# A change to a kernel

A Trainium2 kernel in Tile for eight cores. Each change is traced through the code before it is run; then its result is given, and at the end why.

## The inputs

From the reference program:

~~~python
kernel_name = 'mk_xattn_ffn_d1_seqx_r4_1f0990'
~~~

The reference program's inputs, by name, type and shape, before any split over the cores:

~~~text
x: bfloat16 [16, 256, 512]
ctx_2048: bfloat16 [16, 256, 512]
L0_xattn_Wq: bfloat16 [512, 512]
L0_xattn_bq: bfloat16 [512]
L0_xattn_Wk: bfloat16 [512, 512]
L0_xattn_bk: bfloat16 [512]
L0_xattn_Wv: bfloat16 [512, 512]
L0_xattn_bv: bfloat16 [512]
L0_xattn_Wo: bfloat16 [512, 512]
L0_xattn_bo: bfloat16 [512]
L0_ffn_gate_weight: bfloat16 [8, 512]
L0_ffn_gate_up_weights: bfloat16 [8, 704, 512]
L0_ffn_down_weights: bfloat16 [8, 512, 352]
L0_ffn_shared_gate_up: bfloat16 [1408, 512]
L0_ffn_shared_down: bfloat16 [512, 704]
~~~

## The kernel

This version passes the check below.

~~~python
import concourse.bass as bass
import concourse.tile as tile
from concourse import mybir
from concourse.masks import make_identity
BF = mybir.dt.bfloat16
F32 = mybir.dt.float32
U32 = mybir.dt.uint32
ALU = mybir.AluOpType
ACTF = mybir.ActivationFunctionType
AX = mybir.AxisListType
R8 = ("core_a", "core_b", "hbm")
GROUPS = [list(range(8))]
NEG = -1.0e30
CAP = 128
NS = 8 * CAP
def input_shard_spec():
    return {
        "x": (R8, None, None),
        "ctx_2048": (R8, None, None),
        "L0_ffn_gate_up_weights": (R8, None, None),
        "L0_ffn_down_weights": (R8, None, None),
        "L0_ffn_shared_gate_up": (R8, None),
        "L0_ffn_shared_down": (R8, None),
    }
def kernel(tc, ins, outs):
    nc = tc.nc
    out = outs[0]
    D = 512
    x_d = ins["x"][:, :, :].rearrange("a s d -> (a s) d").rearrange("(t p) d -> p t d", p=128)
    c_d = ins["ctx_2048"][:, :, :].rearrange("a s d -> (a s) d").rearrange("(t p) d -> p t d", p=128)
    xs = [nc.dram_tensor("xs_scratch%d" % b, [NS, D], BF) for b in range(2)]
    ys = [nc.dram_tensor("ys_scratch%d" % b, [NS, D], BF) for b in range(2)]
    from contextlib import ExitStack
    with ExitStack() as es:
        const = es.enter_context(tc.sbuf_pool(name="const", bufs=1))
        wts = es.enter_context(tc.sbuf_pool(name="wts", bufs=1))
        sml = es.enter_context(tc.sbuf_pool(name="sml", bufs=2))
        psp = es.enter_context(tc.psum_pool(name="ps", bufs=2))
        work_cm = tc.sbuf_pool(name="work", bufs=2)
        work = work_cm.__enter__()
        early_cm = tc.sbuf_pool(name="early", bufs=1)
        early = early_cm.__enter__()
        big_cm = tc.psum_pool(name="psbig", bufs=1)
        bigp = big_cm.__enter__()
        ident = const.tile([128, 128], BF, name="ident")
        make_identity(nc, ident[:])
        ctx_sb = wts.tile([128, 4, D], BF, name="ctx_sb", tag="cx")
        x_sb = wts.tile([128, 4, D], BF, name="x_sb", tag="xx")
        wn = {n: early.tile([128, 4, D], BF, name="wn_" + n, tag="wn", bufs=3) for n in "kqvo"}
        dn_w = early.tile([128, 4, D], BF, name="dn_n", tag="wn", bufs=3)
        dn_n = dn_w[:].rearrange("p a b -> p (a b)")[:, 0:4 * 352].rearrange("p (c f) -> p c f", c=4)
        wsrc = {n: ins["L0_xattn_W" + n][:, :].rearrange("(c p) d -> p c d", p=128) for n in "kvqo"}
        gu_n = wts.tile([128, 6, D], BF, name="gu_n", tag="gs")
        sgu_n = early.tile([128, 2, D], BF, name="sgu_n")
        sd_n = early.tile([64, 704], BF, name="sd_n")
        gw_n = early.tile([8, D], BF, name="gw_n")
        brow = early.tile([128, 3, D], BF, name="brow")
        bo_bc = early.tile([128, D], BF, name="bo_bc")
        nc.vector.memset(brow[:], 0.0)
        sgu_src = ins["L0_ffn_shared_gate_up"]
        gu_src = ins["L0_ffn_gate_up_weights"]
        nc.sync.dma_start(out=ctx_sb[:, 0:2], in_=c_d[:, 0:2])
        nc.scalar.dma_start(out=wn["k"][:], in_=wsrc["k"])
        nc.sync.dma_start(out=x_sb[:, 0:2], in_=x_d[:, 0:2])
        nc.scalar.dma_start(out=wn["q"][:], in_=wsrc["q"])
        for i, n in enumerate("kvq"):
            nc.sync.dma_start(out=brow[0:1, i, :], in_=ins["L0_xattn_b" + n][:].rearrange("(o d) -> o d", o=1))
        nc.sync.dma_start(out=wn["v"][:], in_=wsrc["v"])
        nc.sync.dma_start(out=ctx_sb[:, 2:4], in_=c_d[:, 2:4])
        nc.sync.dma_start(out=x_sb[:, 2:4], in_=x_d[:, 2:4])
        nc.sync.dma_start(out=sgu_n[:, 0, :], in_=sgu_src[0:128, :])
        nc.sync.dma_start(out=sgu_n[0:48, 1, :], in_=sgu_src[128:176, :])
        nc.sync.dma_start(out=gu_n[:, 0:5, :], in_=gu_src[0, 0:640, :].rearrange("(c p) d -> p c d", p=128))
        nc.sync.dma_start(out=gu_n[0:64, 5, :], in_=gu_src[0, 640:704, :])
        nc.sync.dma_start(out=bo_bc[:], in_=ins["L0_xattn_bo"][:].rearrange("(o d) -> o d", o=1).to_broadcast([128, D]))
        nc.sync.dma_start(out=sd_n[:], in_=ins["L0_ffn_shared_down"][:, :])
        nc.sync.dma_start(out=gw_n[:], in_=ins["L0_ffn_gate_weight"][:, :])
        nc.sync.dma_start(out=wn["o"][:], in_=wsrc["o"])
        nc.sync.dma_start(out=dn_n, in_=ins["L0_ffn_down_weights"][0, :, :].rearrange("(c p) f -> p c f", p=128))
        ones = const.tile([128, 128], BF, name="ones")
        nc.vector.memset(ones[:], 1.0)
        mhalf = const.tile([128, 2], F32, name="mhalf")
        nc.vector.memset(mhalf[:], -0.5)
        sel = const.tile([128, 4, 2, 16], BF, name="sel")
        nc.vector.memset(sel[:], 0.0)
        nc.gpsimd.affine_select(out=sel[:], in_=sel[:], pattern=[[0, 4], [-1, 2], [0, 16]],
                                compare_op=ALU.not_equal, fill=1.0, base=0, channel_multiplier=1)
        mneg = const.tile([128, 8, 2, 16], BF, name="mneg")
        nc.vector.memset(mneg[:], NEG)
        nc.gpsimd.affine_select(out=mneg[:], in_=mneg[:], pattern=[[0, 8], [-1, 2], [0, 16]],
                                compare_op=ALU.not_equal, fill=0.0, base=0, channel_multiplier=1)
        zrow = early.tile([128, D], BF, name="zrow")
        nc.vector.memset(zrow[:], 0.0)
        econst = const.tile([128, 2, 8], F32, name="econst")
        nc.vector.memset(econst[:], 2.718281828459045)
        upper = const.tile([128, 128], BF, name="upper")
        iota8 = const.tile([128, 8], F32, name="iota8")
        ebase = const.tile([128, 8], F32, name="ebase")
        def late_consts():
            nc.gpsimd.affine_select(out=upper[:], in_=ones[:], pattern=[[1, 128]],
                                    compare_op=ALU.is_gt, fill=0.0, base=0, channel_multiplier=-1)
            nc.gpsimd.iota(iota8[:], pattern=[[1, 8]], base=0, channel_multiplier=0, allow_small_or_imprecise_dtypes=True)
            nc.gpsimd.iota(ebase[:], pattern=[[CAP, 8]], base=0, channel_multiplier=0, allow_small_or_imprecise_dtypes=True)
        flip = [0]
        def evac(o, i):
            flip[0] ^= 1
            if flip[0]:
                nc.vector.tensor_copy(o, i)
            else:
                nc.scalar.copy(o, i)
        def ln_stats(src, nm):
            st = sml.tile([128, 2, 6], F32, name="st" + nm)
            mv = sml.tile([128, 2, 2], F32, name="mv" + nm)
            rs = sml.tile([128, 2], F32, name="rs" + nm)
            for t in range(2):
                nc.vector.bn_stats(st[:, t], src[:, t])
            for t in range(2):
                nc.vector.bn_aggr(mv[:, t], st[:, t])
            nc.vector.tensor_scalar(out=rs[:], in0=mv[:, :, 1], scalar1=1e-5, scalar2=None, op0=ALU.add)
            nc.gpsimd.tensor_tensor(out=rs[:], in0=rs[:], in1=mhalf[:], op=ALU.pow)
            return mv, rs
        def ln_norm(dst, src, mr):
            mv, rs = mr
            for t in range(2):
                nc.vector.tensor_scalar(out=dst[:, t], in0=src[:, t], scalar1=mv[:, t, 0:1], scalar2=rs[:, t:t + 1],
                                        op0=ALU.subtract, op1=ALU.mult)
        def tok_T(src, dst, b):
            tp = psp.tile([128, 4, 2, 128], BF, name="tp", tag="tp")
            for t in range(2):
                for c in range(4):
                    nc.tensor.transpose(tp[:, c, t, :], src[:, t, c * 128:(c + 1) * 128], ident[:])
            return tp
        def w_T(src, dst, act=False):
            for c2 in range(2):
                tp = psp.tile([128, 2, 4, 128], BF, name="tp", tag="tp")
                for c in range(2):
                    for r in range(4):
                        nc.tensor.transpose(tp[:, c, r, :], src[:, r, (c2 * 2 + c) * 128:(c2 * 2 + c + 1) * 128], ident[:])
                (nc.vector.tensor_copy if c2 and not act else nc.scalar.copy)(dst[:, c2 * 2:c2 * 2 + 2, :], tp[:].rearrange("p c r k -> p c (r k)"))
        ctxT = early.tile([128, 4, D], BF, name="ctxT")
        ctxV = {}
        wT = {n: early.tile([128, 4, D], BF, name="wT_" + n, tag="wT", bufs=3) for n in "kqvo"}
        xnT = early.tile([128, 4, D], BF, name="xnT")
        KT = early.tile([128, 4, D], BF, name="KT")
        QT = early.tile([128, 4, D], BF, name="QT")
        V2 = early.tile([128, 4, D], BF, name="V2")
        x1 = wts.tile([128, 4, D], F32, name="x1")
        xn = early.tile([128, 4, D], BF, name="xn")
        def project(n, lhs, bias_idx):
            p = psp.tile([128, D], F32, name="mm", tag="mm")
            for c in range(4):
                nc.tensor.matmul(p[:], lhsT=lhs(c), rhs=wT[n][:, c, :], start=(c == 0), stop=(c == 3 and bias_idx is None))
            if bias_idx is not None:
                nc.tensor.matmul(p[:], lhsT=ones[:], rhs=brow[:, bias_idx, :], start=False, stop=True)
            return p
        def do_K(t):
            p = project("k", lambda c: ctxT[:, c, t * 128:(t + 1) * 128], 0)
            s = work.tile([128, D], BF, name="k_sb", tag="pj", bufs=3)
            nc.scalar.copy(s[:], p[:])
            nc.vector.transpose(KT[:, t, :].rearrange("p (q h) -> p h q", h=16), s[:])
        def do_Q(t):
            p = project("q", lambda c: xnT[:, c, t * 128:(t + 1) * 128], 2)
            s = work.tile([128, D], BF, name="q_sb", tag="pj", bufs=3)
            nc.scalar.copy(s[:], p[:])
            nc.vector.transpose(QT[:, t, :].rearrange("p (q h) -> p h q", h=16), s[:])
        def do_V(t):
            return do_V2(t, do_V1(t))
        def do_V1(t):
            p = project("v", lambda c: ctxV[t // 2][:, c, (t % 2) * 128:(t % 2 + 1) * 128], 1)
            s = work.tile([128, D], BF, name="v_sb", tag="vsb", bufs=2)
            nc.scalar.copy(s[:], p[:])
            return s
        def do_V2(t, s):
            vt = work.tile([128, D], BF, name="vt", tag="pj", bufs=3)
            nc.vector.transpose(vt[:], s[:])
            nc.vector.transpose(V2[:, t, :], vt[:].rearrange("p (g b s) -> p b s g", g=16, s=2))
        def ctx_T(b):
            tp = tok_T(ctx_sb[:, 2 * b:2 * b + 2], None, b)
            nc.vector.tensor_copy(ctxT[:, :, b * 256:(b + 1) * 256], tp[:].rearrange("p c t k -> p c (t k)"))
            ctxV[b] = early.tile([128, 4, 256], BF, name="ctxV", tag="ctxV", bufs=2)
            for t in range(2):
                nc.scalar.copy(ctxV[b][:, :, t * 128:(t + 1) * 128].rearrange("p c (g j e) -> p c g j e", j=4, g=4),
                               tp[:, :, t, :].rearrange("p c (j g e) -> p c g j e", j=4, g=4))
        def xn_T(b):
            tp = tok_T(xn[:, 2 * b:2 * b + 2], None, b)
            nc.scalar.copy(xnT[:, :, b * 256:(b + 1) * 256], tp[:].rearrange("p c t k -> p c (t k)"))
        S = bigp.tile([128, 4, 2, 256], F32, name="big", tag="big", bufs=1)
        def scores(b):
            for j in range(4):
                nc.tensor.matmul(S[:, j, b, :], lhsT=sel[:].rearrange("p c s h -> p (c s h)"),
                                 rhs=mneg[:].rearrange("p b s g -> p (b s g)"), start=True, stop=False, skip_group_check=True)
            for tt in range(2):
                t = b * 2 + tt
                for i in range(4):
                    for c in range(4):
                        for j in range(4):
                            o = (8 * c + 2 * i) * 16
                            nc.tensor.matmul(S[32 * c:32 * c + 32, j, b, tt * 128 + i * 32: tt * 128 + i * 32 + 32],
                                             lhsT=QT[32 * j:32 * j + 32, t, o:o + 32], rhs=KT[32 * j:32 * j + 32, t, o:o + 32],
                                             start=False, stop=True, skip_group_check=True,
                                             tile_position=(32 * j, 32 * c))
        def softmax_a(b):
            Sv = S[:, :, b, :].rearrange("p j (b k) -> p j b k", k=32)
            mx = sml.tile([128, 4, 8], F32, name="mx")
            nc.vector.tensor_reduce(out=mx[:], in_=Sv, axis=AX.X, op=ALU.max)
            nc.vector.tensor_tensor(out=Sv, in0=Sv, in1=mx[:].unsqueeze(3).to_broadcast([128, 4, 8, 32]), op=ALU.subtract)
            ex = work.tile([128, 4, 8, 32], BF, name="ex", bufs=2)
            nc.scalar.activation(ex[:], Sv, ACTF.Exp)
            return ex
        def softmax_b(ex):
            sm = sml.tile([128, 4, 8], F32, name="sm")
            nc.vector.tensor_reduce(out=sm[:], in_=ex[:], axis=AX.X, op=ALU.add)
            nc.vector.reciprocal(sm[:], sm[:])
            nc.vector.tensor_tensor(out=ex[:], in0=ex[:], in1=sm[:].unsqueeze(3).to_broadcast([128, 4, 8, 32]), op=ALU.mult)
        def softmax_c(ex):
            wt_ = work.tile([128, 4, 8, 32], BF, name="wgtT", bufs=1)
            nc.vector.transpose(wt_[:].rearrange("p j b k -> p (j b k)"), ex[:].rearrange("p j b k -> p (j b k)"))
            return wt_
        def av(b, wt_):
            for tt in range(2):
                t = b * 2 + tt
                v2 = V2[:, t, :].rearrange("p (b d) -> p b d", d=32)
                for i in range(4):
                    for j in range(4):
                        for c in range(4):
                            ov = S[32 * j:32 * j + 32, c, b, tt * 128:(tt + 1) * 128].rearrange("p (h e) -> p e h", h=16)
                            nc.tensor.matmul(ov[:, 2 * i:2 * i + 2, :],
                                             lhsT=v2[32 * c:32 * c + 32, j * 4 + i, :],
                                             rhs=wt_[32 * c:32 * c + 32, j, tt * 4 + i, :],
                                             start=True, stop=True, skip_group_check=True,
                                             tile_position=(32 * c, 32 * j))
            osb = work.tile([128, 2, 16, 4, 8], BF, name="osb", bufs=1)
            at = work.tile([128, 2, D], BF, name="at", bufs=1)
            for tt in range(2):
                nc.scalar.copy(osb[:, tt].rearrange("p h c e -> p c h e"),
                                   S[:, :, b, tt * 128:(tt + 1) * 128].rearrange("p c (h e) -> p c h e", h=16))
                nc.vector.transpose(at[:, tt], osb[:, tt].rearrange("p h c e -> p (h c e)"))
            return at
        def at_T(b, at):
            tp = psp.tile([128, 4, 2, 128], BF, name="tp", tag="tp")
            for t in range(2):
                for c in range(4):
                    nc.tensor.transpose(tp[:, c, t, :], at[:, t, c * 128:(c + 1) * 128], ident[:])
            atT = work.tile([128, 4, 2, 128], BF, name="atT", bufs=1)
            nc.scalar.copy(atT[:], tp[:])
            return atT
        def o_proj(b, atT):
            for t in range(2):
                p = project("o", lambda c: atT[:, c, t, :], None)
                nc.vector.tensor_tensor(out=x1[:, 2 * b + t, :], in0=p[:], in1=x1[:, 2 * b + t, :], op=ALU.add)
            return ln_stats(x1[:, 2 * b:2 * b + 2, :], "b")
        def o_norm(b, mr):
            ln_norm(h2[:, 2 * b:2 * b + 2, :], x1[:, 2 * b:2 * b + 2, :], mr)
        def h2_T(b):
            tp = psp.tile([128, 4, 2, 128], BF, name="tp", tag="tp")
            for t in range(2):
                for c in range(4):
                    nc.tensor.transpose(tp[:, c, t, :], h2[:, 2 * b + t, c * 128:(c + 1) * 128], ident[:])
            nc.scalar.copy(h2T[:, :, b * 256:(b + 1) * 256], tp[:].rearrange("p c t k -> p c (t k)"))
        guT = early.tile([128, 4, 704], BF, name="guT")
        dnT = early.tile([128, 3, D], BF, name="dnT")
        sguT = early.tile([128, 4, 176], BF, name="sguT")
        sdT = early.tile([128, 6, 64], BF, name="sdT")
        nc.vector.memset(dnT[0:32, 2, :], 0.0)
        nc.vector.memset(sdT[0:64, 5, :], 0.0)
        gwT = wts.tile([128, 4, 8], BF, name="gwT")
        a_gu = wts.tile([128, 8, 4 * 704], BF, name="a_gu")
        a_dn = wts.tile([128, 8, 3 * D], BF, name="a_dn")
        a_sgu = wts.tile([128, 4, 1408], BF, name="a_sgu")
        a_sd = wts.tile([128, 8, 6 * 64], BF, name="a_sd")
        def sgu_T():
            tp = psp.tile([128, 4, 176], BF, name="tp", tag="tp")
            for c in range(4):
                nc.tensor.transpose(tp[:, c, 0:128], sgu_n[:, 0, c * 128:(c + 1) * 128], ident[:])
                nc.tensor.transpose(tp[:, c, 128:176], sgu_n[0:48, 1, c * 128:(c + 1) * 128], ident[0:48, 0:48])
            evac(sguT[:], tp[:])
        def gu_T():
            for c in range(4):
                tp = psp.tile([128, 704], BF, name="tp", tag="tp")
                for r in range(6):
                    pr = 128 if r < 5 else 64
                    nc.tensor.transpose(tp[:, r * 128:r * 128 + pr], gu_n[0:pr, r, c * 128:(c + 1) * 128], ident[0:pr, 0:pr])
                nc.scalar.copy(guT[:, c, :], tp[:])
        def dn_T():
            tp = psp.tile([128, 6, 64], BF, name="tp", tag="tp")
            for f in range(6):
                f0 = f * 128 if f < 5 else 576
                nc.tensor.transpose(tp[:, f, :], sd_n[:, f0:f0 + 128], ident[0:64, 0:64])
            nc.scalar.copy(sdT[:, 0:5, :], tp[:, 0:5, :])
            nc.scalar.copy(sdT[64:128, 5, :], tp[64:128, 5, :])
            for f, f0 in enumerate((0, 128, 224)):
                tp = psp.tile([128, 4, 128], BF, name="tp", tag="tp")
                for c in range(4):
                    nc.tensor.transpose(tp[:, c, :], dn_n[:, c, f0:f0 + 128], ident[:])
                tpv = tp[:].rearrange("p c k -> p (c k)")
                if f < 2:
                    nc.scalar.copy(dnT[:, f, :], tpv)
                else:
                    nc.scalar.copy(dnT[32:64, f, :], tpv[32:64])
                    nc.scalar.copy(dnT[64:128, f, :], tpv[64:128])
            tp = psp.tile([128, 4, 8], BF, name="tp", tag="tp")
            for c in range(4):
                nc.tensor.transpose(tp[:, c, :], gw_n[:, c * 128:(c + 1) * 128], ident[0:8, 0:8])
            nc.scalar.copy(gwT[:], tp[:])
        Mall = wts.tile([128, 4, 8], BF, name="Mall")
        idx_s = wts.tile([128, 8], U32, name="idx_s")
        idx_g = wts.tile([128, 8], U32, name="idx_g")
        wgt2 = wts.tile([128, 4, 2], F32, name="wgt2")
        lgs = wts.tile([128, 4, 8], F32, name="lgs")
        m8s = wts.tile([128, 4, 8], F32, name="m8s")
        okm = wts.tile([128, 4, 2], F32, name="okm")
        ohall = wts.tile([128, 4, 2, 8], F32, name="ohall")
        nmax = wts.tile([1, 2], F32, name="nmax")
        nmaxu = wts.tile([1, 1], U32, name="nmaxu")
        cntu = wts.tile([1, 2, 8], U32, name="cntu")
        last_dve = {}
        scat = [[], []]
        SYNC = mybir.DependencyInfo(mybir.DependencyClass.Sync, mybir.DependencyReason.DATA)
        def gating(b):
            ts_ = (2 * b, 2 * b + 1)
            lp = psp.tile([128, 2, 8], F32, name="mm", tag="mm")
            for k, t in enumerate(ts_):
                for c in range(4):
                    nc.tensor.matmul(lp[:, k, :], lhsT=h2T[:, c, t * 128:(t + 1) * 128], rhs=gwT[:, c, :], start=(c == 0), stop=(c == 3))
            lg = lgs[:, 2 * b:2 * b + 2, :]
            nc.vector.tensor_copy(lg, lp[:])
            ix = sml.tile([128, 2, 8], U32, name="ix")
            for k, t in enumerate(ts_):
                nc.vector.max(m8s[:, t, :], lgs[:, t, :])
            for k, t in enumerate(ts_):
                nc.vector.max_index(ix[:, k, :], m8s[:, t, :], lgs[:, t, :])
            ixf = sml.tile([128, 2, 2], F32, name="ixf")
            nc.vector.tensor_copy(ixf[:], ix[:, :, 0:2])
            oh = ohall[:, 2 * b:2 * b + 2]
            nc.vector.tensor_tensor(out=oh, in0=iota8[:].unsqueeze(1).unsqueeze(1).to_broadcast([128, 2, 2, 8]),
                                    in1=ixf[:].unsqueeze(3).to_broadcast([128, 2, 2, 8]), op=ALU.is_equal)
            nc.vector.tensor_tensor(out=Mall[:, 2 * b:2 * b + 2, :], in0=oh[:, :, 0, :], in1=oh[:, :, 1, :], op=ALU.add)
            return ixf
        def gating2(b, ixf):
            ts_ = (2 * b, 2 * b + 1)
            oh = ohall[:, 2 * b:2 * b + 2]
            rp = psp.tile([128, 3, 8], F32, name="mm", tag="mm")
            nc.tensor.matmul(rp[:, 0, :], lhsT=upper[:], rhs=Mall[:, 2 * b, :], start=True, stop=True)
            nc.tensor.matmul(rp[:, 1, :], lhsT=ones[:], rhs=Mall[:, 2 * b, :], start=True, stop=False)
            nc.tensor.matmul(rp[:, 1, :], lhsT=upper[:], rhs=Mall[:, 2 * b + 1, :], start=False, stop=True)
            nc.tensor.matmul(rp[:, 2, :], lhsT=ones[:], rhs=Mall[:, 2 * b, :], start=True, stop=False)
            nc.tensor.matmul(rp[:, 2, :], lhsT=ones[:], rhs=Mall[:, 2 * b + 1, :], start=False, stop=True)
            rk = sml.tile([128, 2, 8], F32, name="rk")
            nc.vector.tensor_tensor(out=rk[:], in0=rp[:, 0:2], in1=ebase[:].unsqueeze(1).to_broadcast([128, 2, 8]), op=ALU.add)
            cnt = sml.tile([1, 8], F32, name="cnt")
            nc.scalar.copy(cnt[:], rp[0:1, 2, :])
            pr = sml.tile([128, 2, 2, 8], F32, name="pr")
            nc.vector.tensor_tensor(out=pr[:], in0=oh, in1=rk[:].unsqueeze(2).to_broadcast([128, 2, 2, 8]), op=ALU.mult)
            sl = sml.tile([128, 2, 2], F32, name="sl")
            nc.vector.tensor_reduce(out=sl[:], in_=pr[:], axis=AX.X, op=ALU.add)
            r_ = sml.tile([128, 2, 2], F32, name="r_")
            nc.vector.scalar_tensor_tensor(out=r_[:], in0=ixf[:], scalar=-float(CAP), in1=sl[:], op0=ALU.mult, op1=ALU.add)
            ok = okm[:, 2 * b:2 * b + 2, :]
            nc.vector.tensor_scalar(out=ok, in0=r_[:], scalar1=float(CAP), scalar2=None, op0=ALU.is_lt)
            nc.vector.tensor_tensor(out=idx_g[:, 4 * b:4 * b + 4].rearrange("p (k a) -> p k a", a=2), in0=sl[:], in1=ok, op=ALU.mult)
            ov = sml.tile([128, 2, 2], F32, name="ov")
            nc.vector.tensor_scalar(out=ov[:], in0=r_[:], scalar1=float(CAP), scalar2=100000.0, op0=ALU.is_ge, op1=ALU.mult)
            nc.vector.tensor_tensor(out=idx_s[:, 4 * b:4 * b + 4].rearrange("p (k a) -> p k a", a=2), in0=sl[:], in1=ov[:], op=ALU.add)
            for k, t in enumerate(ts_):
                for a in range(2):
                    col = 2 * t + a
                    sc = nc.gpsimd.indirect_dma_start(out=xs[b][:, :], out_offset=bass.IndirectOffsetOnAxis(ap=idx_s[:, col:col + 1], axis=0),
                                                      in_=h2[:, t, :], in_offset=None, bounds_check=NS - 1, oob_is_err=False)
                    tc.add_manual_dep(sc.ins, zf[b].ins.name, SYNC, reason="zero rows first")
                    for p_ in scat[b]:
                        tc.declare_no_dep(sc.ins, p_.ins, reason="slots are distinct rows")
                    scat[b].append(sc)
            nc.vector.tensor_scalar(out=cntu[:, b, :], in0=cnt[:], scalar1=16.0, scalar2=float(CAP), op0=ALU.max, op1=ALU.min)
            nc.vector.tensor_reduce(out=nmax[:, b:b + 1], in_=cnt[:], axis=AX.X, op=ALU.max)
            if b == 1:
                nc.vector.tensor_tensor(out=nmaxu[:], in0=nmax[:, 0:1], in1=nmax[:, 1:2], op=ALU.max)
        def gate_w(b):
            ts2 = slice(2 * b, 2 * b + 2)
            wr = choice_weights(b)
            nc.vector.tensor_tensor(out=wgt2[:, ts2], in0=wr[:], in1=okm[:, ts2], op=ALU.mult)
        def choice_weights(b):
            ts2 = slice(2 * b, 2 * b + 2)
            ee = sml.tile([128, 2, 8], F32, name="ee")
            es_ = sml.tile([128, 2], F32, name="es")
            wr = sml.tile([128, 2, 2], F32, name="wr")
            nc.vector.tensor_tensor(out=ee[:], in0=m8s[:, ts2], in1=m8s[:, ts2, 0:1].to_broadcast([128, 2, 8]), op=ALU.subtract)
            nc.gpsimd.tensor_tensor(out=ee[:], in0=econst[:], in1=ee[:], op=ALU.pow)
            nc.vector.tensor_reduce(out=es_[:], in_=ee[:], axis=AX.X, op=ALU.add)
            nc.vector.reciprocal(es_[:], es_[:])
            nc.vector.tensor_tensor(out=wr[:], in0=ee[:, :, 0:2], in1=es_[:].unsqueeze(2).to_broadcast([128, 2, 2]), op=ALU.mult)
            return wr
        def overflow(b):
            ts2 = slice(2 * b, 2 * b + 2)
            wr = choice_weights(b)
            no = sml.tile([128, 2, 2], F32, name="no")
            nc.vector.tensor_scalar(out=no[:], in0=okm[:, ts2], scalar1=-1.0, scalar2=1.0, op0=ALU.mult, op1=ALU.add)
            nc.vector.tensor_tensor(out=no[:], in0=no[:], in1=wr[:], op=ALU.mult)
            w8 = sml.tile([128, 2, 2, 8], F32, name="w8")
            nc.vector.tensor_tensor(out=w8[:], in0=ohall[:, ts2], in1=no[:].unsqueeze(3).to_broadcast([128, 2, 2, 8]), op=ALU.mult)
            cw = sml.tile([128, 2, 8], F32, name="cw")
            nc.vector.tensor_tensor(out=cw[:], in0=w8[:, :, 0], in1=w8[:, :, 1], op=ALU.add)
            for e in range(8):
                ad = sml.tile([128, 3, 256], BF, name="ad")
                for i, f0 in enumerate((0, 128, 224)):
                    p = psp.tile([128, 2, 256], F32, name="mm", tag="mm")
                    for k in range(2):
                        for c in range(4):
                            nc.tensor.matmul(p[:, k, :], lhsT=a_gu[:, e, c * 704 + 352 * k + f0:c * 704 + 352 * k + f0 + 128],
                                             rhs=h2T[:, c, b * 256:(b + 1) * 256], start=(c == 0), stop=(c == 3))
                    sg = sml.tile([128, 256], BF, name="sg", tag="sg", bufs=3)
                    nc.scalar.activation(sg[:], p[:, 0, :], ACTF.Silu)
                    nc.vector.tensor_tensor(out=ad[:, i, :], in0=p[:, 1, :], in1=sg[:], op=ALU.mult)
                for k in range(2):
                    pd = psp.tile([128, D], F32, name="mm", tag="mm")
                    for i in range(3):
                        nc.tensor.matmul(pd[:], lhsT=ad[:, i, k * 128:(k + 1) * 128], rhs=a_dn[:, e, i * D:(i + 1) * D],
                                         start=(i == 0), stop=(i == 2))
                    t = 2 * b + k
                    nc.vector.scalar_tensor_tensor(out=x1[:, t, :], in0=pd[:], scalar=cw[:, k, e:e + 1], in1=x1[:, t, :],
                                                   op0=ALU.mult, op1=ALU.add)
        sch = (0, 128, 256, 384, 512, 576)
        def shared_gu(b, i0=0, i1=6):
            for i, f0 in enumerate(sch):
                if not i0 <= i < i1:
                    continue
                p = psp.tile([128, 2, 256], F32, name="mm", tag="mm")
                for k in range(2):
                    for c in range(4):
                        nc.tensor.matmul(p[:, k, :], lhsT=a_sgu[:, c, 704 * k + f0:704 * k + f0 + 128],
                                         rhs=h2T[:, c, b * 256:(b + 1) * 256], start=(c == 0), stop=(c == 3))
                sg = sml.tile([128, 256], BF, name="sg", tag="sg", bufs=3)
                nc.scalar.activation(sg[:], p[:, 0, :], ACTF.Silu)
                nc.vector.tensor_tensor(out=sact[:, i, b * 256:(b + 1) * 256], in0=p[:, 1, :], in1=sg[:], op=ALU.mult)
        EV = mybir.EngineType
        with tc.manual_schedule(engines={EV.DVE, EV.Activation, EV.PE, EV.Pool, EV.SP}), \
                tc.collective(replica_groups=GROUPS, shared_outs=[a_sgu[:], a_gu[:], a_sd[:], a_dn[:]], sems=4) as cc:
            ctx_T(0)
            w_T(wn["k"], wT["k"])
            mr = ln_stats(x_sb[:, 0:2], "a")
            do_K(0)
            ln_norm(xn[:, 0:2], x_sb[:, 0:2], mr)
            do_K(1)
            w_T(wn["q"], wT["q"])
            xn_T(0)
            late_consts()
            do_Q(0)
            do_Q(1)
            w_T(wn["v"], wT["v"])
            mr = ln_stats(x_sb[:, 2:4], "a")
            scores(0)
            sv0 = do_V1(0)
            ex0 = softmax_a(0)
            sv1 = do_V1(1)
            ln_norm(xn[:, 2:4], x_sb[:, 2:4], mr)
            do_V2(0, sv0)
            ctx_T(1)
            xn_T(1)
            softmax_b(ex0)
            wt0 = softmax_c(ex0)
            sgu_T()
            i0 = cc.remote_dma_broadcast_einops(a_sgu[:], sguT[:], remote_sem=cc.sems[0], repeat="R p c f -> S p c (R f)")
            do_V2(1, sv1)
            do_K(2)
            do_K(3)
            gu_T()
            i1 = cc.remote_dma_broadcast_einops(a_gu[:], guT[:].rearrange("p c f -> p (c f)"), remote_sem=cc.sems[1], repeat="R p f -> S p R f")
            do_Q(2)
            do_Q(3)
            at0 = av(0, wt0)
            w_T(wn["o"], wT["o"], act=True)
            sv2 = do_V1(2)
            scores(1)
            atT0 = at_T(0, at0)
            for t in range(4):
                nc.gpsimd.tensor_tensor(out=x1[:, t, :], in0=x_sb[:, t, :], in1=bo_bc[:], op=ALU.add)
            ex1 = softmax_a(1)
            mr0 = o_proj(0, atT0)
            sv3 = do_V1(3)
            dn_T()
            i2 = cc.remote_dma_broadcast_einops(a_dn[:], dnT[:].rearrange("p c f -> p (c f)"), remote_sem=cc.sems[2], repeat="R p f -> S p R f")
            i3 = cc.remote_dma_broadcast_einops(a_sd[:], sdT[:].rearrange("p c f -> p (c f)"), remote_sem=cc.sems[3], repeat="R p f -> S p R f")
            cc.wait_inc(cc.sems[0], i0, acquire=[a_sgu[:]])
            cc.wait_inc(cc.sems[1], i1, acquire=[a_gu[:]])
            cc.wait_inc(cc.sems[2], i2, acquire=[a_dn[:]])
            cc.wait_inc(cc.sems[3], i3, acquire=[a_sd[:]])
            h2 = wts.tile([128, 4, D], BF, name="h2", tag="xx")
            h2T = wts.tile([128, 4, D], BF, name="h2T", tag="cx")
            sact = wts.tile([128, 6, D], BF, name="sact", tag="gs")
            zf = []
            for b in range(2):
                zf.append(nc.sync.dma_start(out=xs[b][:, :].rearrange("(n p) d -> p n d", p=128), in_=zrow[:].unsqueeze(1).to_broadcast([128, NS // 128, D])))
            do_V2(2, sv2)
            o_norm(0, mr0)
            h2_T(0)
            softmax_b(ex1)
            do_V2(3, sv3)
            ixf0 = gating(0)
            wt1 = softmax_c(ex1)
            gating2(0, ixf0)
            at1 = av(1, wt1)
            shared_gu(0, 0, 2)
            atT1 = at_T(1, at1)
            shared_gu(0, 2, 3)
            mr1 = o_proj(1, atT1)
            shared_gu(0, 3, 5)
            o_norm(1, mr1)
            shared_gu(0, 5, 6)
            h2_T(1)
            ixf1 = gating(1)
            shared_gu(1, 0, 1)
            gating2(1, ixf1)
            shared_gu(1, 1, 6)
        n_big = nc.values_load(nmaxu[0:1, 0:1], min_val=0, max_val=256,
                               skip_runtime_bounds_check_because="a batch has 256 tokens, so no count is larger")
        with tc.If(n_big > CAP):
            overflow(0)
            overflow(1)
        big_cm.__exit__(None, None, None)
        early_cm.__exit__(None, None, None)
        work_cm.__exit__(None, None, None)
        late = es.enter_context(tc.tile_pool(name="late", bufs=1, reuse_waits="tile"))
        psf = es.enter_context(tc.tile_pool(name="psffn", bufs=2, space=bass.MemoryType.PSUM, reuse_waits="tile"))
        actR = late.tile([128, 3, NS], BF, name="actR")
        gup = [psf.tile([128, 2, 2, 128], F32, name="gu%d" % k, tag="gu%d" % k, bufs=1) for k in range(2)]
        for k in range(2):
            nc.vector.memset(gup[k][:], 0.0)
        def load_xg(b):
            xg = late.tile([128, 8, D], BF, name="xg", tag="xg", bufs=1)
            for g in range(2):
                ld = nc.sync.dma_start(out=xg[:, 4 * g:4 * g + 4, :], in_=xs[b][g * 512:(g + 1) * 512, :].rearrange("(n p) d -> p n d", p=128))
                for p_ in scat[b]:
                    tc.add_manual_dep(ld.ins, p_.ins.name, SYNC, reason="all rows are in place")
            return xg
        def xg_T(xg, xgT, pair):
            tp = psp.tile([128, 4, 2, 128], BF, name="tp", tag="tp")
            for k in range(2):
                for c in range(4):
                    nc.tensor.transpose(tp[:, c, k, :], xg[:, 2 * pair + k, c * 128:(c + 1) * 128], ident[:])
            evac(xgT[:, :, pair * 256:(pair + 1) * 256], tp[:].rearrange("p c t k -> p c (t k)"))
        def slot_shapes(b):
            _, n = nc.values_load_multi_w_load_instructions(cntu[0:1, b, :], engines=[EV.PE], min_val=16, max_val=CAP,
                                                            skip_runtime_bounds_check_because="counts are clamped to 16..CAP")
            sr = [nc.tensor.shape_register(8 * b + e) for e in range(8)]
            for e in range(8):
                nc.tensor.move_shape([sr[e]], [[(1, n[e])]])
            return sr
        def routed_gu(pair, xgT, sr):
            for i, f0 in enumerate((0, 128, 224)):
                p = gup[(pair * 3 + i) % 2]
                for k in range(2):
                    for q in range(2):
                        e = 2 * pair + q
                        for c in range(4):
                            nc.tensor.matmul(p[:, k, q, :].shape_from_register(sr[e]),
                                             lhsT=a_gu[:, e, c * 704 + 352 * k + f0:c * 704 + 352 * k + f0 + 128],
                                             rhs=xgT[:, c, e * CAP:(e + 1) * CAP].shape_from_register(sr[e]), start=(c == 0), stop=(c == 3))
                sg = sml.tile([128, 256], BF, name="sg", tag="sg", bufs=3)
                nc.scalar.activation(sg[:], p[:, 0].rearrange("p q n -> p (q n)"), ACTF.Silu)
                nc.vector.tensor_tensor(out=actR[:, i, pair * 256:(pair + 1) * 256], in0=p[:, 1].rearrange("p q n -> p (q n)"), in1=sg[:], op=ALU.mult)
        def routed_down(b, pair):
            yt = late.tile([128, 2, D], BF, name="yt", tag="yt", bufs=3)
            for q in range(2):
                e = 2 * pair + q
                pd = psf.tile([128, D], F32, name="pd", tag="pd")
                for i in range(3):
                    nc.tensor.matmul(pd[:], lhsT=actR[:, i, e * CAP:(e + 1) * CAP], rhs=a_dn[:, e, i * D:(i + 1) * D],
                                     start=(i == 0), stop=(i == 2))
                evac(yt[:, q, :], pd[:])
            nc.sync.dma_start(out=ys[b][pair * 256:(pair + 1) * 256, :].rearrange("(m p) d -> p m d", p=128), in_=yt[:])
        def routed(b, xg):
            xgT = late.tile([128, 4, NS], BF, name="xgT", tag="xgT", bufs=1)
            sr = slot_shapes(b)
            xg_T(xg, xgT, 0)
            xg_T(xg, xgT, 1)
            for pr_ in range(4):
                routed_gu(pr_, xgT, sr)
                if pr_ < 2:
                    xg_T(xg, xgT, pr_ + 2)
                if pr_:
                    routed_down(b, pr_ - 1)
            routed_down(b, 3)
        def gathers(b):
            gt = [late.tile([128, D], BF, name="gt%d" % k, tag="gt%d" % k, bufs=1) for k in range(4)]
            for k in range(4):
                nc.gpsimd.indirect_dma_start(out=gt[k][:], out_offset=None, in_=ys[b][:, :],
                                             in_offset=bass.IndirectOffsetOnAxis(ap=idx_g[:, 4 * b + k:4 * b + k + 1], axis=0),
                                             bounds_check=NS - 1, oob_is_err=False)
            return gt
        ob = [late.tile([128, D], BF, name="ob%d" % t) for t in range(4)]
        every = [late.tile([128, 8, D], BF, name="every%d" % t, tag="every%d" % t) for t in range(4)]
        o_d = out[:, :, :].rearrange("a s d -> (a s) d").rearrange("(r t p) d -> p r t d", r=8, p=128)
        def shared_down(b, gt):
            for k in range(2):
                t = 2 * b + k
                pd = psf.tile([128, D], F32, name="pd", tag="pd")
                for i in range(6):
                    nc.tensor.matmul(pd[:], lhsT=sact[:, i, t * 128:(t + 1) * 128], rhs=a_sd[:, :, i * 64:(i + 1) * 64], start=(i == 0), stop=(i == 5))
                nc.vector.tensor_tensor(out=x1[:, t, :], in0=pd[:], in1=x1[:, t, :], op=ALU.add)
        def combine(b, gt):
            for k in range(2):
                t = 2 * b + k
                nc.vector.scalar_tensor_tensor(out=x1[:, t, :], in0=gt[2 * k][:], scalar=wgt2[:, t, 0:1], in1=x1[:, t, :], op0=ALU.mult, op1=ALU.add)
                nc.vector.scalar_tensor_tensor(out=ob[t][:], in0=gt[2 * k + 1][:], scalar=wgt2[:, t, 1:2], in1=x1[:, t, :], op0=ALU.mult, op1=ALU.add)
        xg0 = load_xg(0)
        routed(0, xg0)
        shared_down(0, None)
        gt0 = gathers(0)
        xg1 = load_xg(1)
        with tc.collective(replica_groups=GROUPS, shared_outs=[e[:] for e in every], sems=4) as cc:
            def send(t):
                inc = cc.remote_dma_broadcast_einops(every[t][:], ob[t][:], remote_sem=cc.sems[t], repeat="R p f -> S p R f")
                cc.wait_inc(cc.sems[t], inc, acquire=[every[t][:]])
                nc.sync.dma_start(out=o_d[:, :, t, :], in_=every[t][:])
            gate_w(0)
            gate_w(1)
            combine(0, gt0)
            send(0)
            send(1)
            routed(1, xg1)
            shared_down(1, None)
            gt1 = gathers(1)
            combine(1, gt1)
            send(2)
            send(3)
~~~

## The check

Each version is built for the chip and then run in the instruction-level simulator with its race detector on. The run must end, and the outputs must be finite and agree with the reference within bounds. A version can fail by a data race, a semaphore race, a deadlock, NaN or inf, wrong values, a read of memory that it has not written, or a refusal by the build. The simulator fills memory that was never written with NaN and refuses most reads of bytes that still belong to an earlier tile. Tile gives a tile its slot at its first write; tiles of one tag take their slots in the order in which the code first writes them, while other ready work may be reordered; a deadlock over slots is found when the kernel is built.

## Change 1, to the kernel above

~~~diff
--- before.py
+++ after.py
@@ -42,6 +42,8 @@
         early = early_cm.__enter__()
         big_cm = tc.psum_pool(name="psbig", bufs=1)
         bigp = big_cm.__enter__()
+        ones = const.tile([128, 128], BF, name="ones")
+        nc.vector.memset(ones[:], 1.0)
         ident = const.tile([128, 128], BF, name="ident")
         make_identity(nc, ident[:])
         ctx_sb = wts.tile([128, 4, D], BF, name="ctx_sb", tag="cx")
@@ -77,8 +79,6 @@
         nc.sync.dma_start(out=gw_n[:], in_=ins["L0_ffn_gate_weight"][:, :])
         nc.sync.dma_start(out=wn["o"][:], in_=wsrc["o"])
         nc.sync.dma_start(out=dn_n, in_=ins["L0_ffn_down_weights"][0, :, :].rearrange("(c p) f -> p c f", p=128))
-        ones = const.tile([128, 128], BF, name="ones")
-        nc.vector.memset(ones[:], 1.0)
         mhalf = const.tile([128, 2], F32, name="mhalf")
         nc.vector.memset(mhalf[:], -0.5)
         sel = const.tile([128, 4, 2, 16], BF, name="sel")
@@ -273,7 +273,7 @@
             for c in range(4):
                 nc.tensor.transpose(tp[:, c, 0:128], sgu_n[:, 0, c * 128:(c + 1) * 128], ident[:])
                 nc.tensor.transpose(tp[:, c, 128:176], sgu_n[0:48, 1, c * 128:(c + 1) * 128], ident[0:48, 0:48])
-            evac(sguT[:], tp[:])
+            nc.scalar.copy(sguT[:], tp[:])
         def gu_T():
             for c in range(4):
                 tp = psp.tile([128, 704], BF, name="tp", tag="tp")
@@ -374,24 +374,26 @@
             nc.vector.tensor_reduce(out=nmax[:, b:b + 1], in_=cnt[:], axis=AX.X, op=ALU.max)
             if b == 1:
                 nc.vector.tensor_tensor(out=nmaxu[:], in0=nmax[:, 0:1], in1=nmax[:, 1:2], op=ALU.max)
-        def gate_w(b):
+        def gate_w(b, ee):
             ts2 = slice(2 * b, 2 * b + 2)
-            wr = choice_weights(b)
+            wr = choice_weights_b(ee)
             nc.vector.tensor_tensor(out=wgt2[:, ts2], in0=wr[:], in1=okm[:, ts2], op=ALU.mult)
-        def choice_weights(b):
+        def choice_weights_a(b):
             ts2 = slice(2 * b, 2 * b + 2)
             ee = sml.tile([128, 2, 8], F32, name="ee")
+            nc.vector.tensor_tensor(out=ee[:], in0=m8s[:, ts2], in1=m8s[:, ts2, 0:1].to_broadcast([128, 2, 8]), op=ALU.subtract)
+            nc.gpsimd.tensor_tensor(out=ee[:], in0=econst[:], in1=ee[:], op=ALU.pow)
+            return ee
+        def choice_weights_b(ee):
             es_ = sml.tile([128, 2], F32, name="es")
             wr = sml.tile([128, 2, 2], F32, name="wr")
-            nc.vector.tensor_tensor(out=ee[:], in0=m8s[:, ts2], in1=m8s[:, ts2, 0:1].to_broadcast([128, 2, 8]), op=ALU.subtract)
-            nc.gpsimd.tensor_tensor(out=ee[:], in0=econst[:], in1=ee[:], op=ALU.pow)
             nc.vector.tensor_reduce(out=es_[:], in_=ee[:], axis=AX.X, op=ALU.add)
             nc.vector.reciprocal(es_[:], es_[:])
             nc.vector.tensor_tensor(out=wr[:], in0=ee[:, :, 0:2], in1=es_[:].unsqueeze(2).to_broadcast([128, 2, 2]), op=ALU.mult)
             return wr
         def overflow(b):
             ts2 = slice(2 * b, 2 * b + 2)
-            wr = choice_weights(b)
+            wr = choice_weights_b(choice_weights_a(b))
             no = sml.tile([128, 2, 2], F32, name="no")
             nc.vector.tensor_scalar(out=no[:], in0=okm[:, ts2], scalar1=-1.0, scalar2=1.0, op0=ALU.mult, op1=ALU.add)
             nc.vector.tensor_tensor(out=no[:], in0=no[:], in1=wr[:], op=ALU.mult)
@@ -434,81 +436,86 @@
         EV = mybir.EngineType
         with tc.manual_schedule(engines={EV.DVE, EV.Activation, EV.PE, EV.Pool, EV.SP}), \
                 tc.collective(replica_groups=GROUPS, shared_outs=[a_sgu[:], a_gu[:], a_sd[:], a_dn[:]], sems=4) as cc:
+            warm = psp.tile([128, D], F32, name="mm", tag="mm")
+            for k in range(20):
+                nc.tensor.matmul(warm[:, 0:128], lhsT=ones[:], rhs=ones[:], start=True, stop=True)
             ctx_T(0)
+            mr = ln_stats(x_sb[:, 0:2], "a")
             w_T(wn["k"], wT["k"])
-            mr = ln_stats(x_sb[:, 0:2], "a")
+            ln_norm(xn[:, 0:2], x_sb[:, 0:2], mr)
             do_K(0)
-            ln_norm(xn[:, 0:2], x_sb[:, 0:2], mr)
             do_K(1)
+            xn_T(0)
             w_T(wn["q"], wT["q"])
-            xn_T(0)
             late_consts()
+            ctx_T(1)
+            mr = ln_stats(x_sb[:, 2:4], "a")
             do_Q(0)
             do_Q(1)
+            ln_norm(xn[:, 2:4], x_sb[:, 2:4], mr)
             w_T(wn["v"], wT["v"])
-            mr = ln_stats(x_sb[:, 2:4], "a")
             scores(0)
+            xn_T(1)
             sv0 = do_V1(0)
             ex0 = softmax_a(0)
             sv1 = do_V1(1)
-            ln_norm(xn[:, 2:4], x_sb[:, 2:4], mr)
             do_V2(0, sv0)
-            ctx_T(1)
-            xn_T(1)
             softmax_b(ex0)
             wt0 = softmax_c(ex0)
             sgu_T()
             i0 = cc.remote_dma_broadcast_einops(a_sgu[:], sguT[:], remote_sem=cc.sems[0], repeat="R p c f -> S p c (R f)")
+            gu_T()
+            i1 = cc.remote_dma_broadcast_einops(a_gu[:], guT[:].rearrange("p c f -> p (c f)"), remote_sem=cc.sems[1], repeat="R p f -> S p R f")
             do_V2(1, sv1)
             do_K(2)
             do_K(3)
-            gu_T()
-            i1 = cc.remote_dma_broadcast_einops(a_gu[:], guT[:].rearrange("p c f -> p (c f)"), remote_sem=cc.sems[1], repeat="R p f -> S p R f")
+            at0 = av(0, wt0)
+            for t in range(4):
+                nc.gpsimd.tensor_tensor(out=x1[:, t, :], in0=x_sb[:, t, :], in1=bo_bc[:], op=ALU.add)
             do_Q(2)
             do_Q(3)
-            at0 = av(0, wt0)
-            w_T(wn["o"], wT["o"], act=True)
+            atT0 = at_T(0, at0)
+            w_T(wn["o"], wT["o"])
+            mr0 = o_proj(0, atT0)
+            scores(1)
+            h2 = wts.tile([128, 4, D], BF, name="h2", tag="xx")
+            h2T = wts.tile([128, 4, D], BF, name="h2T", tag="cx")
+            sact = wts.tile([128, 6, D], BF, name="sact", tag="gs")
+            zf = []
+            for b in range(2):
+                zf.append(nc.sync.dma_start(out=xs[b][:, :].rearrange("(n p) d -> p n d", p=128), in_=zrow[:].unsqueeze(1).to_broadcast([128, NS // 128, D])))
             sv2 = do_V1(2)
-            scores(1)
-            atT0 = at_T(0, at0)
-            for t in range(4):
-                nc.gpsimd.tensor_tensor(out=x1[:, t, :], in0=x_sb[:, t, :], in1=bo_bc[:], op=ALU.add)
+            dn_T()
+            o_norm(0, mr0)
+            h2_T(0)
             ex1 = softmax_a(1)
-            mr0 = o_proj(0, atT0)
             sv3 = do_V1(3)
-            dn_T()
+            ixf0 = gating(0)
+            do_V2(2, sv2)
+            gating2(0, ixf0)
             i2 = cc.remote_dma_broadcast_einops(a_dn[:], dnT[:].rearrange("p c f -> p (c f)"), remote_sem=cc.sems[2], repeat="R p f -> S p R f")
             i3 = cc.remote_dma_broadcast_einops(a_sd[:], sdT[:].rearrange("p c f -> p (c f)"), remote_sem=cc.sems[3], repeat="R p f -> S p R f")
             cc.wait_inc(cc.sems[0], i0, acquire=[a_sgu[:]])
             cc.wait_inc(cc.sems[1], i1, acquire=[a_gu[:]])
             cc.wait_inc(cc.sems[2], i2, acquire=[a_dn[:]])
             cc.wait_inc(cc.sems[3], i3, acquire=[a_sd[:]])
-            h2 = wts.tile([128, 4, D], BF, name="h2", tag="xx")
-            h2T = wts.tile([128, 4, D], BF, name="h2T", tag="cx")
-            sact = wts.tile([128, 6, D], BF, name="sact", tag="gs")
-            zf = []
-            for b in range(2):
-                zf.append(nc.sync.dma_start(out=xs[b][:, :].rearrange("(n p) d -> p n d", p=128), in_=zrow[:].unsqueeze(1).to_broadcast([128, NS // 128, D])))
-            do_V2(2, sv2)
-            o_norm(0, mr0)
-            h2_T(0)
+            do_V2(3, sv3)
             softmax_b(ex1)
-            do_V2(3, sv3)
-            ixf0 = gating(0)
             wt1 = softmax_c(ex1)
-            gating2(0, ixf0)
+            shared_gu(0, 0, 2)
             at1 = av(1, wt1)
-            shared_gu(0, 0, 2)
+            shared_gu(0, 2, 4)
             atT1 = at_T(1, at1)
-            shared_gu(0, 2, 3)
+            shared_gu(0, 4, 5)
             mr1 = o_proj(1, atT1)
-            shared_gu(0, 3, 5)
+            shared_gu(0, 5, 6)
             o_norm(1, mr1)
-            shared_gu(0, 5, 6)
             h2_T(1)
             ixf1 = gating(1)
             shared_gu(1, 0, 1)
             gating2(1, ixf1)
+            ee0 = choice_weights_a(0)
+            ee1 = choice_weights_a(1)
             shared_gu(1, 1, 6)
         n_big = nc.values_load(nmaxu[0:1, 0:1], min_val=0, max_val=256,
                                skip_runtime_bounds_check_because="a batch has 256 tokens, so no count is larger")
@@ -611,8 +618,8 @@
                 inc = cc.remote_dma_broadcast_einops(every[t][:], ob[t][:], remote_sem=cc.sems[t], repeat="R p f -> S p R f")
                 cc.wait_inc(cc.sems[t], inc, acquire=[every[t][:]])
                 nc.sync.dma_start(out=o_d[:, :, t, :], in_=every[t][:])
-            gate_w(0)
-            gate_w(1)
+            gate_w(0, ee0)
+            gate_w(1, ee1)
             combine(0, gt0)
             send(0)
             send(1)
~~~

### Trace

**Step 1. Hunks in order.**
- `ones` and its memset move ahead of `ident`; same pool `const`, same shape.
- `sgu_T` evacuates with `nc.scalar.copy` instead of `evac`; this touches `sguT`, tag `tp`, and the parity of `flip`.
- `choice_weights` splits into `choice_weights_a(b)`, which allocates and fills `ee`, and `choice_weights_b(ee)`, which allocates `es_` and `wr`. `gate_w` takes `ee`; `overflow` calls both halves.
- The scheduled block gains `warm` (tag `mm`) with 20 matmuls. Its calls are reordered: `ctx_T(1)`, `xn_T(1)`, `gu_T`, the `x1` adds, `at_T`, `o_proj(0)`, `scores(1)`, `h2`/`h2T`/`sact`/`zf`, `dn_T`, gating of batch 0 and the collective waits. `ee0` and `ee1` are made near its end.
- In the last collective, `gate_w(0, ee0)` and `gate_w(1, ee1)` consume them.

**Step 2. `warm` and `ones`.** `nc.tensor.matmul(warm[:, 0:128], lhsT=ones[:], rhs=ones[:], start=True, stop=True)` reads 128×128 bf16 operands. `nc.vector.memset(ones[:], 1.0)` now precedes it. The output is 128 fp32 columns, 512 bytes in one bank. Each of the 20 repeats has `start=True`, so it overwrites. Nothing reads `warm`; its slot is freed after the twentieth matmul. `mm` has two slots, so K of tile 0 takes the other and K of tile 1 takes this one after that release. Nothing later is needed for it.

**Step 3. Weight slots.** `wT` has three slots: k, q and v, then o. Does o wait on a later event? `wT["o"]` needs the slot of k, whose last reader is `do_K(3)`. The new order has `do_K(2)`, `do_K(3)`, then `av(0)`, `do_Q(2)`, `do_Q(3)`, `at_T`, and only then `w_T(wn["o"], wT["o"])`. The release comes earlier. In `wn`, o follows k and dn follows q; both transposes are issued early, and `dn_T` comes after `w_T` of o.

**Step 4. Projection slots.** `vsb` has two slots: `sv0`, `sv1`, `sv2`, `sv3`. `do_V1(2)` follows `do_V2(0, sv0)`, and `do_V1(3)` follows `do_V2(1, sv1)`. `ctxV` has two slots for two batches, so moving `ctx_T(1)` up is free. `do_V2(1)` stands before `do_K(2)`, and the `pj` tiles are each consumed inside their own helper.

**Step 5. Reused `wts` slots.** Does `h2` overwrite a live `x_sb`? Tag `xx`: the last readers are the four `x1` adds, issued before `o_proj(0)` and before `h2` is created; the first write is `o_norm(0)`. Tag `cx`: `ctx_sb` is last read in `ctx_T(1)`, well before `h2_T(0)`. Tag `gs`: `gu_n` is last read in `gu_T`, before `shared_gu`. The adds also precede `o_proj(0)`, which reads `x1`. `zf` is now defined before `gating2(0)`, which reads `zf[b].ins`.

**Step 6. Scores in PSUM.** `S` is four banks, with both batches in each bank j (1 KiB each). The `mneg` matmul of `scores(1)` has `start=True`, so it clears the bits of the whole bank. The Trainium skill's PSUM page says that only bits are cleared, not data. Batch 0 has finished accumulating: `softmax_a(0)` and `av(0)`, with its `osb` copies, are all issued before `scores(1)`. The `av` writes have `start=True` and accumulate nothing. Same-bank accesses within one tensor from different engines are serialized by Tile. No value is lost.

**Step 7. Gating and collective order.** `gating(0)` reads `gwT`, written in `dn_T`, which now precedes it, and `h2T` from `h2_T(0)`. `gating2(0)` reads `upper` and `ebase` from `late_consts`. `shared_gu(0, 0, 2)` reads `a_sgu` after `cc.wait_inc(cc.sems[0], i0, acquire=[a_sgu[:]])`. The sources `sguT`, `guT`, `dnT` and `sdT` are each written before their broadcasts.

**Step 8. Slots of `ee`.** The pool is `sml = ... bufs=2`, and the tile is `ee = sml.tile([128, 2, 8], F32, name="ee")` with no explicit `bufs`. Every call of `choice_weights_a` creates it on the same line under the same name, hence one tag with two slots. First writes in code order:
1. `ee0 = choice_weights_a(0)` takes slot 0.
2. `ee1 = choice_weights_a(1)` takes slot 1.
3. `overflow(0)`: `choice_weights_b(choice_weights_a(0))` needs slot 0.
4. `overflow(1)` needs slot 1.

When is slot 0 free? `ee0` has its last readers in `gate_w(0, ee0)`: `nc.vector.tensor_reduce(out=es_[:], in_=ee[:], ...)` and the `wr` multiply. Those lines are in the second collective, after the `tc.If` block, `routed(0, xg0)` and `gathers(0)`. Before the change, each `ee` was filled and fully read inside one call, so two slots were enough.

**Step 9. Could the reads move ahead of the `If`?** Ready work outside the manual block may be reordered, so this needs checking. The `tensor_reduce` of `gate_w(0)` writes an `es_` tile (tag `es`). Tiles of one tag are first written in code order, and the `es_` of `overflow(0)` and `overflow(1)` come before that of `gate_w(0)`. So the `gate_w(0)` read of `ee0` must follow `overflow(0)`'s first write of `es_`. That write is a reduce of the third `ee`, which cannot be written until `ee0` is released. The loop closes: third `ee` → release of `ee0` → `gate_w(0)` → `es_` order → `overflow(0)` → third `ee`. Reordering does not open it.

**Step 10. Does a condition that is false at run time save it?** `with tc.If(n_big > CAP)` is decided on the chip, but both overflow calls are traced and given slots when the kernel is built. The cycle exists whatever the counts are.

**Step 11. Remaining places.** The last collective otherwise keeps its order of `combine`, `send` and `routed(1, xg1)`. The scalar copy in `sgu_T` reads a PSUM tile into SBUF, which is legal for that engine. `econst[:]` and `ee[:]` for the `pow` on `nc.gpsimd` are both in SBUF. The flipped `evac` parity only swaps engines for later copies.

**Step 12. Weighing.** The reordering, the warm-up matmuls and the reused slots all close. The one fault is that `ee0` and `ee1` stay live across two further allocations of a two-slot tag, and it holds on every schedule. The forecast is that the build finds a slot deadlock at the `ee` tile in `overflow(0)`, before any simulation.

Verdict before the run: it deadlocks (chance of passing: 4 in 100).

### Result

The version deadlocked.

~~~text
concourse.bass_interp.DeadlockException: Deadlock detected!
Tile ee_1502 (needed by I-1501, BassTileConditionalBlock from kernel.py::522) is waiting for a slot of tag 'ee' (without tag= or offset=, a tile's tag is its name) of pool 'sml' (bufs=2); all of that tag's slots are held by ee_1427, ee_1430.
Tile xgT_2726 (needed by I-2777, InstTensorCopy from kernel.py::108) is waiting for a slot of tag 'xgT' (without tag= or offset=, a tile's tag is its name) of pool 'late' (bufs=1); all of that tag's slots are held by xgT_2309.
Tile tp_2845 (needed by I-2846, InstMatmult from kernel.py::545) is waiting for a slot of tag 'tp' (without tag= or offset=, a tile's tag is its name) of pool 'ps' (bufs=2); all of that tag's slots are held by tp_2768, tp_2778.
If the tiles on a line above must be live at the same time, raise bufs= for their tag or give some of them another tag.
Core 0, ins I-2388, InstActivation from kernel.py::565 deadlocked waiting for instruction I-2272, InstActivation from kernel.py::413 to start in instruction I-2388
Core 0, ins I-2389, InstTensorTensor from kernel.py::566 deadlocked waiting for instruction I-2388, InstActivation from kernel.py::565 to complete in instruction I-2389
Core 0, ins I-2407, InstActivation from kernel.py::565 deadlocked waiting for instruction I-2388, InstActivation from kernel.py::565 to start in instruction I-2407
Core 0, ins I-2408, InstTensorTensor from kernel.py::566 deadlocked waiting for instruction I-2407, InstActivation from kernel.py::565 to complete in instruction I-2408
Core 0, ins I-2409, InstMatmult from kernel.py::561 deadlocked waiting for instruction I-2388, InstActivation from kernel.py::565 to complete in instruction I-2409
Core 0, ins I-2409, InstMatmult from kernel.py::561 deadlocked waiting for instruction I-2389, InstTensorTensor from kernel.py::566 to complete in instruction I-2409
[cut]
~~~

## Trying a fix

Steps 8 to 10 found it: `ee_1427` and `ee_1430` are `ee0` and `ee1`, holding both `sml` slots; `ee_1502` is the tile the `tc.If` block (I-1501) wants for `overflow`. Passing the two existing tiles into `overflow` supplies the same values without further slots or SBUF.

~~~diff
--- before.py
+++ after.py
@@ -392,7 +392,7 @@
             nc.vector.tensor_tensor(out=wr[:], in0=ee[:, :, 0:2], in1=es_[:].unsqueeze(2).to_broadcast([128, 2, 2]), op=ALU.mult)
             return wr
-        def overflow(b):
+        def overflow(b, ee):
             ts2 = slice(2 * b, 2 * b + 2)
-            wr = choice_weights_b(choice_weights_a(b))
+            wr = choice_weights_b(ee)
             no = sml.tile([128, 2, 2], F32, name="no")
             nc.vector.tensor_scalar(out=no[:], in0=okm[:, ts2], scalar1=-1.0, scalar2=1.0, op0=ALU.mult, op1=ALU.add)
@@ -521,6 +521,6 @@
                                skip_runtime_bounds_check_because="a batch has 256 tokens, so no count is larger")
         with tc.If(n_big > CAP):
-            overflow(0)
-            overflow(1)
+            overflow(0, ee0)
+            overflow(1, ee1)
         big_cm.__exit__(None, None, None)
         early_cm.__exit__(None, None, None)
~~~

Only two `ee` tiles are ever made, one per slot, so nothing waits for their release. `choice_weights_b` only reads `ee`, so `gate_w` finds it unchanged after the `If`. Its `es` and `wr` tiles are used up inside each call, and two slots still suffice. No space total grows. What remains is the chance that the deadlock hid another fault in the reordered block, whose slots and reads close in code order. Chance of passing: 88 in 100.

The patched version passed the check.

The passing run confirms that the slot cycle was the only fault the check saw; the patched version was not run on a chip. The patch cures the fault: `overflow` reads `ee0` and `ee1`, and the split of `choice_weights` and the whole reordering stay. It gives up only the recomputation of `ee` inside the `If`. The reordered hunks passed together, so none is proven alone. The `wr` tile is not used up inside `choice_weights_b`, as the try has it: it is returned, and `overflow` or `gate_w` reads it before the next `wr` is made, so two slots still suffice.

## Why change 1 failed

The rule, from the stated check and the message, is that tiles of one name share `bufs` slots and are first written in code order. A slot is freed only after its tile's last access, read or write. In the kernel before the change, each `ee` was filled and read out within one `choice_weights` call, so no tile of that name was still needed when a later one asked for its slot.

On a chip. The build stops while the instructions are being ordered, so no program exists and nothing reaches a chip.

The trace in hindsight. The forecast was right. Steps 8 and 9 decided it, and both hold where the verdict rests on them: two `ee` tiles held across the block, and the `es_` order that keeps `gate_w(0)` behind it.

Step 8's "needs slot 0" and "needs slot 1", and step 9's link from the third `ee` to the release of `ee0`, assume which slot falls to which tile; the message shows only that both are held. The cycle closes for either slot, because the `es_` tile of `gate_w(1)`, which reads `ee1`, also comes after those of both `overflow` calls in code order.

The first run settles that the conditional block waits for an `ee` slot. It leaves steps 2 to 7 open, though the patched version, which keeps those reorderings, passed.

To carry over. When a helper is split so that its tile outlives the call, count against `bufs` the tiles of that tag that must be live at the same time, and with them every one made in a conditional block that they stay live across, even if that block may never run.
